# A change to a kernel

A Trainium2 kernel in raw Bass. Each change is traced through the code before it is run; then its result is given, and at the end why.

## The inputs

The reference program's inputs, by name, type and shape:

~~~text
x: float32 [32, 128, 128]
cond_1024: float32 [32, 128]
L0_cond_weight: float32 [128, 128]
L0_attn_W_qkv: float32 [128, 3072]
L0_attn_W_out: float32 [1024, 128]
L0_cond2_W_f: float32 [128, 128]
L0_cond2_b_f: float32 [128]
L0_cond2_W_i: float32 [128, 128]
L0_cond2_b_i: float32 [128]
L0_cond2_W_h: float32 [128, 128]
L0_cond2_b_h: float32 [128]
L0_ffn_cn_w1: float32 [128, 128]
L0_ffn_cn_b1: float32 [128]
L0_ffn_cn_w2: float32 [128, 64]
L0_ffn_cn_b2: float32 [64]
L0_ffn_cn_w3: float32 [64, 32]
L0_ffn_cn_b3: float32 [32]
L0_ffn_cn_w4: float32 [32, 1]
L0_ffn_cn_b4: float32 [1]
L0_ffn_gc_w1: float32 [128, 64]
L0_ffn_gc_b1: float32 [64]
L0_ffn_gc_w2: float32 [64, 32]
L0_ffn_gc_b2: float32 [32]
L0_ffn_gc_w3: float32 [32, 1]
L0_ffn_gc_b3: float32 [1]
L0_ffn_adaptive_range: float32 [1]
L1_cond_gate_w: float32 [384, 4]
L1_cond_gate_b: float32 [4]
L1_cond_time_w: float32 [128, 8]
L1_cond_time_b: float32 [8]
L1_cond_ew1: float32 [4, 128, 512]
L1_cond_eb1: float32 [4, 512]
L1_cond_ew2: float32 [4, 512, 128]
L1_cond_eb2: float32 [4, 128]
L1_cond_sw1: float32 [128, 512]
L1_cond_sb1: float32 [512]
L1_cond_sw2: float32 [512, 128]
L1_cond_sb2: float32 [128]
L1_attn_Wq: float32 [128, 128]
L1_attn_bq: float32 [128]
L1_attn_Wk: float32 [128, 128]
L1_attn_bk: float32 [128]
L1_attn_Wv: float32 [128, 128]
L1_attn_bv: float32 [128]
L1_attn_gamma: float32 [128]
L1_attn_beta: float32 [128]
L1_cond2_base_layer: float32 [128, 128]
L1_cond2_w1: float32 [128, 128]
L1_cond2_b1: float32 [128]
L1_cond2_w2: float32 [128, 2048]
L1_cond2_b2: float32 [2048]
L1_cond2_ln_g: float32 [128]
L1_cond2_ln_b: float32 [128]
L1_ffn_slot_init: float32 [64, 128]
L1_ffn_w1: float32 [256, 64]
L1_ffn_b1: float32 [64]
L1_ffn_w2: float32 [64, 64]
L1_ffn_b2: float32 [64]
L1_ffn_tau: float32 [1]
L1_ffn_Wih: float32 [384, 128]
L1_ffn_Whh: float32 [384, 128]
L1_ffn_bih: float32 [384]
L1_ffn_bhh: float32 [384]
L1_ffn_wq: float32 [128, 32]
L1_ffn_bq: float32 [32]
L1_ffn_wk: float32 [128, 32]
L1_ffn_bk: float32 [32]
L1_ffn_wv: float32 [128, 128]
L1_ffn_bv: float32 [128]
L1_ffn_ln_g: float32 [128]
L1_ffn_ln_b: float32 [128]
L1_ffn_wvp: float32 [128, 128]
L1_ffn_bvp: float32 [128]
L1_ffn_wo: float32 [128, 128]
L1_ffn_bo: float32 [128]
~~~

## The kernel

This version passes the check below. Parts that the changes do not touch are left out, as marked.

~~~python
from contextlib import ExitStack
import math
import numpy as np
import concourse.bass as bass
from concourse import mybir
F32 = mybir.dt.float32
F32R = mybir.dt.float32r
ALU = mybir.AluOpType
ACTF = mybir.ActivationFunctionType
AX = mybir.AxisListType
B, T, D = 32, 128, 128
N = B * T
NEG = -1e30
COLS = [
# ... lines 15 to 21 left out
    ("aq", 128), ("bq", 1), ("ak", 128), ("bk", 1), ("av", 128), ("bv", 128), ("gamma", 1), ("beta", 1),
# ... lines 23 to 38 left out
    def wait_ge(self, sem, value):
        if value > self.met.get(sem.num, 0):
            self.eng.wait_ge(sem, value)
            self.met[sem.num] = value
def build(nc, xT_d, w_d, out_d):
    ctx = ExitStack()
    with ctx:
        def sb(name, shape, dt=F32):
            return ctx.enter_context(nc.sbuf_tensor(name, shape, dt))
        def signal(name):
            return ctx.enter_context(nc.semaphore(name))
        PB = [ctx.enter_context(nc.psum_tensor(f"PB{i}", [128, 512], F32)) for i in range(8)]
        W = sb("W", [128, WIDE - FIRST])
        XF = sb("XF", [128, N])
# ... lines 53 to 58 left out
        def w(name, rows=128, a=0, b=None):
            o, c = OFF[name]
            b = c if b is None else b
            if o < FIRST:
                return W1[0:rows, o + a:o + b]
            return W[0:rows, o - FIRST + a:o - FIRST + b]
# ... lines 65 to 86 left out
        CH = 8
        def cs(tile, c, n=512):
            return tile[:, c * n:(c + 1) * n]
# ... lines 90 to 93 left out
        def over(ap, axis, shape):
            return ap.unsqueeze(axis).broadcast_to(shape)
# ... lines 96 to 101 left out
        def load_x(i):
            nc.sync.dma_start(XF[:, i * 1024:(i + 1) * 1024], xT_d[:, i * 1024:(i + 1) * 1024]).then_inc(s_x[i], 16)
# ... lines 104 to 153 left out
        through, drained = {}, {}
# ... lines 155 to 161 left out
        for v in range(NV + 3):
# ... lines 163 to 171 left out
            for s in (2 * v, 2 * v + 1):
                c, i = divmod(s - 22, 16)
# ... lines 174 to 216 left out
        def pool_xs(c):
# ... lines 218 to 220 left out
            nc.gpsimd.tensor_tensor(xs.rearrange("p (b t) -> p b t", b=2), XF[:, c * 256:(c + 1) * 256].rearrange("p (b t) -> p b t", b=2),
                                    over(ysT[:, 2 * c:2 * c + 2], 2, [128, 2, 128]), ALU.mult).then_inc(s_xs, 1)
        def pe_k(n):
            v, pr = divmod(n, 2)
# ... lines 225 to 231 left out
        def dve_qk(n):
            v, pr = divmod(n, 2)
# ... lines 234 to 252 left out
        def pe_S(u):
            v, b = divmod(u, 2)
# ... lines 255 to 322 left out
        def dve_y(j):
# ... lines 324 to 327 left out
            nc.vector.tensor_tensor(XF[:, q], bank("y", j)[:, 0:256], XF[:, q], ALU.add).then_inc(s_y, 1)
        def pe_gated(c, i):
            if i < 3:
# ... lines 331 to 334 left out
                nc.tensor.matmul(bank(kind, c)[:, :], w(("wfT", "wiT", "whT")[i]), cs(XF, c), start=True, stop=True).then_inc(s_gp, 1)
# ... lines 336 to 344 left out
        def dve_gated(c, i):
# ... lines 346 to 358 left out
            if i == 3 and c == CH - 1:
# ... lines 360 to 367 left out
            if i == 7 and c == CH - 1:
# ... lines 369 to 371 left out
            if i == 8:
                dve.wait_ge(s_gl, p + PIN)
                nc.vector.tensor_scalar(IG, IG, 1e-8, None, ALU.add).then_inc(s_gd, 1)
                if c == CH - 1:
                    dve.wait_ge(s_gl, p + PFN)
                    nc.vector.tensor_tensor(SM, cs(HF, c), FG, ALU.mult).then_inc(s_gl, 1)
            if i == 10:
# ... lines 379 to 384 left out
                if c == CH - 1:
# ... lines 386 to 453 left out
        def gate_step(s):
            c, i = divmod(s - 22, 16)
# ... lines 456 to 575 left out
                    if gate_step(s):
                        pool_gated(*gate_step(s))
        pe_attend()
        act_attend()
        dve_attend()
        pool_attend()
        scope.close()
        scratch("s3", 4096, 18432)
        later = ExitStack()
        ctx.callback(later.close)
        HR = later.enter_context(nc.sbuf_tensor("HR", [128, 4096], F32, side="right"))
        EH1, EL1, EH2, EL2 = rr(2048), rr(2048), rr(2048), rr(2048)
        SH1, SL1, SH2, SL2 = rr(512), rr(512), rr(512), rr(512)
        XH, XL = [rr(512) for _ in range(3)], [rr(512) for _ in range(3)]
        HH = [rr(512) for _ in range(5)]
        HL = [rr(512) for _ in range(5)]
        ar03, b4h2 = sm(1), sm(1)
        H1 = [ar(1024) for _ in range(4)]
        H2 = [HR[:, i * 512:(i + 1) * 512] for i in range(4)]
        H3 = [HR[:, i * 512:(i + 1) * 512] for i in range(4, 8)]
        hs, ws, psm, agg = sm(32), sm(32), sm(32), sm(96)
        R = 32
        aeT, hT, mhalf = sm(32), sm(32), sm(4)
        dg = sm(128)
        st6, mv6, r6 = sm(6), sm(2), sm(1)
        G4 = [cs(H1[p], s) for p in range(2) for s in range(2)]
        YT = [cs(H1[2], s) for s in range(2)]
        sc, tmod, lg, wbc = sm(4), sm(8), sm(4), sm(128)
        s1, cmp1, cmp2, rank = sm(1), sm(16), sm(16), sm(4)
        s_set3 = signal("cpl_setup")
        s_h1, s_tw, s_h2, s_h3, s_h4 = signal("h1"), signal("twist"), signal("h2"), signal("h3"), signal("h4")
        s_g1, s_twc, s_g2, s_g3, s_tn = signal("g1"), signal("twisted"), signal("g2"), signal("g3"), signal("tn")
        s_cp, s_cu, s_ct, s_cs, s_x2 = signal("cpl"), signal("cpl_u"), signal("cpl_t"), signal("cpl_s"), signal("x2")
        s_ptw, s_pxs, s_ag = signal("cpl_tw"), signal("x_plus_s"), signal("agg")
        s_ad, s_adl, s_adm, s_hid = signal("adapt_dve"), signal("adapt_pool"), signal("adapt_mm"), signal("hidden")
        s_sph, s_spl = signal("split_hi"), signal("split_lo")
        s_xh, s_xl = signal("xh"), signal("xl")
        s_up, s_ge, s_hha, s_hhd = signal("up"), signal("gelu"), signal("hh_act"), signal("hh_dve")
        s_lop, s_lod, s_dn, s_ty, s_pa = signal("hl_pool"), signal("hl_dve"), signal("down"), signal("down_out"), signal("acc")
# ... lines 615 to 621 stand in the diff
        AGG = {16: [(0, 0), (0, 1)], 22: [(1, 0), (1, 1)], 23: [(2, 0), (2, 1)], 24: [(3, 0), (3, 1)]}
        through3, drained3 = {}, ([], [])
        def passes3(key, sem, value, side=0):
            through3[key] = side, len(drained3[side])
            drained3[side].append((sem, value))
        def plan3():
            for t in range(19):
                if 1 <= t < 4:
                    passes3(("ctx0", t - 1), s_cxa, t)
                for p, y, st in turn_steps(t):
                    m = 4 * y + p
                    if p == 3:
                        plan_small(t)
                    for s in range(2):
                        if st == 0:
                            passes3(("h1", m, s), s_g1, 2 * m + s + 1)
                            if y == 0:
                                passes3(("tw", m, s), s_twc, 2 * p + s + 1, 1)
                        if st == 3:
                            passes3(("h4", m, s), *used(m, s), 1)
                    if st == 1:
                        passes3(("h2", m), s_g2, m + 1)
                    if st == 2:
                        passes3(("h3", m), s_g3, m + 1)
        def used(m, s):
            return (s_cs, 2 * m + s + 1) if m < 8 else (s_x2, 2 * (m - 8) + s + 1)
        def plan_small(t):
            if t == 6:
                passes3("adT", s_ad, 6)
            if t == 7:
                passes3("adm", s_hid, 1)
            if 4 <= t < 7:
                passes3(("ctx", t - 4), s_cxa, t + 1)
        plan3()
        def bank3(key):
            side, n = through3[key]
            return PB[4 * side + n % 4]
        def pe_drained3(key):
            side, n = through3[key]
# ... lines 661 to 719 left out
        def dve_couple(p, y, st, steps=range(4)):
# ... lines 721 to 744 left out
            for s, cp in enumerate(cps if 3 in steps else ()):
# ... lines 746 to 749 left out
                else:
                    dve.wait_ge(s_pxs, c + 1)
                    nc.vector.tensor_tensor(cs(XF, c), cp, cs(XF, c), ALU.add).then_inc(s_x2, 1)
        def pool_couple(p, y, st):
# ... lines 754 to 762 left out
            if y == 1:
                for s in range(2):
                    pool.wait_ge(s_cs, 2 * m + s + 1)
                    nc.gpsimd.tensor_tensor(cs(XF, 2 * p + s), cs(XF, 2 * p + s), cs(S, s), ALU.add).then_inc(s_pxs, 1)
        def dve_agg(p, s):
            c = 2 * p + s
            xb = v4(cs(XF, c))
# ... lines 770 to 772 left out
            t.then_inc(s_ag, 1)
# ... lines 774 to 816 left out
        JOBS = [(0, 4), (1, 4), (2, 4)] + [(c, x) for c in range(2) for x in range(4)] + \
               [(c, x) for c in range(2, CH) for x in ((4, 0, 1, 2, 3) if c > 2 else range(4))]
        NJ = len(JOBS)
        LEN = {0: 512, 1: 352, 2: 344, 3: 512, 4: 512}
        def last_job(c):
            return max(n for n in range(NJ) if JOBS[n][0] == c)
        def added(n):
            return sum(x < 4 for c, x in JOBS[:n + 1])
        def tokens(ap, x):
# ... lines 826 to 831 left out
        for n in range(NJ):
# ... lines 833 to 841 left out
        def act_part(c):
# ... lines 843 to 845 left out
            nc.scalar.activation(XH[c % 3], cs(XF, c), ACTF.Copy).then_inc(s_xh, 1)
        def dve_part(c):
# ... lines 848 to 850 left out
            nc.vector.tensor_tensor(XL[c % 3], cs(XF, c), XH[c % 3], ALU.subtract).then_inc(s_xl, 1)
        def pe_up(n, k):
# ... lines 853 to 855 left out
            pe.wait_ge(s_xl, c + 1)
# ... lines 857 to 860 left out
            pe_pair3(PB[k][:, 0:LEN[x]], wh[:, columns(x, k)], wl[:, columns(x, k)], tokens(XH[c % 3], x), tokens(XL[c % 3], x)).then_inc(s_up, 1)
        def act_up(n, k):
            c, x = JOBS[n]
            b1 = w("eb1", 128, x * 4 + k, x * 4 + k + 1) if x < 4 else w("sb1", 128, k, k + 1)
# ... lines 865 to 870 left out
            nc.scalar.activation(G4[k][:, 0:L], PB[k][:, 0:L], ACTF.Gelu_apprx_tanh, bias=b1).then_inc(s_ge, 1)
            if on_act(n, k):
                act.wait_ge(s_gd, 7 * NGD + GFIN)
                act.wait_ge(s_dn, g - 4)
                act.wait_ge(s_ge, g + 1)
                nc.scalar.activation(HH[g % 5][:, 0:L], G4[k][:, 0:L], ACTF.Copy).then_inc(s_hha, 1)
        def dve_up(n, k):
            L, g = LEN[JOBS[n][1]], 4 * n + k
            dve.wait_ge(s_dn, g - 4)
# ... lines 880 to 884 left out
        def pe_down(n, k):
# ... lines 886 to 889 left out
            if k == 0:
                if n < 2:
                    pe_after_couple(p)
                pe.wait_ge(s_ty, n - 1)
# ... lines 894 to 896 left out
            nc.tensor.matmul(PB[p][:, 0:L], wh, HL[i][:, 0:L], start=False, stop=k == 3).then_inc(s_dn, 1)
        def dve_down(n, k):
# ... lines 899 to 902 left out
            dve.wait_ge(s_dn, 4 * n + 4)
            if x == 4:
                nc.vector.tensor_scalar(cs(HF, c), PB[4 + j][:, 0:L], w("sb2"), None, ALU.add).then_inc(s_ty, 1)
# ... lines 906 to 910 left out
            nc.vector.scalar_tensor_tensor(YT[j][:, 0:L].rearrange("p (b t) -> p b t", b=4), PB[4 + j][:, 0:L].rearrange("p (b t) -> p b t", b=4),
                                           w("eb2", 128, x, x + 1), over(wbc[:, x * 32 + 4 * c:x * 32 + 4 * c + 4], 2, [128, 4, L // 4]),
                                           ALU.add, ALU.mult).then_inc(s_ty, 1)
        def dve_add(n):
# ... lines 915 to 919 left out
            dve.wait_ge(s_ty, n + 1)
# ... lines 921 to 941 left out
        def dve_gating(i):
# ... lines 943 to 945 left out
            if i == 0:
                dve.wait_ge(s_ag, 8)
# ... lines 948 to 1010 left out
        def pe_query(c, out):
            nc.tensor.matmul(out[:, :], w("aq"), cs(HF, c), start=True, stop=True).then_inc(s_qp, 1)
        def act_query(c, out, QT):
            if c:
                act.wait_ge(s_q[(c - 1) % 2], spreads(c - 1))
            act.wait_ge(s_qp, c + 1)
            nc.scalar.activation(QT, out[:, :], ACTF.Relu, bias=w("bq")).then_inc(s_qt, 1)
# ... lines 1018 to 1033 left out
        def parts_before(n):
            if n == 1:
                return [2]
            return [JOBS[n][0] + 1] if n < NJ and 2 <= JOBS[n][0] < CH - 1 and JOBS[n][1] == 2 else []
        def gate7_steps(t):
            return {0: range(3, 7), 1: range(7, 11), 2: range(11, 15)}.get(t, ())
        def pe_layers():
# ... lines 1041 to 1058 left out
            for n in range(NJ + 1):
                for k in range(4):
# ... lines 1061 to 1064 left out
                    if AHEAD.get((n, k)) == 1:
                        pe_keysum(0, PB[7])
                        pe.wait_ge(s_qt, 1)
                        pe_key(0, PB[6])
                    if n < NJ:
                        pe_up(n, k)
                    if n and 4 * n + k < 4 * NJ + 3:
# ... lines 1072 to 1074 left out
        def act_layers():
# ... lines 1076 to 1092 left out
            for n in range(NJ + 1):
                for c in parts_before(n):
                    act_part(c)
                for k in range(4):
# ... lines 1097 to 1101 left out
                    if n < NJ:
                        act_up(n, k)
        def dve_layers():
# ... lines 1105 to 1125 left out
                            dve_couple(p, y, st)
            for n in range(NJ + 1):
                for c in parts_before(n):
                    dve_part(c)
                for k in range(4):
                    if AHEAD.get((n, k)) == 2:
                        dve_key(0, PB[7], RAW[1])
                    if n < NJ:
                        dve_up(n, k)
                    if n == 0 and k:
                        dve_couple(3, 2, 4, [(0,), (2,), (3,)][k - 1])
                    if n > 1 and k == 0:
                        dve_add(n - 2)
                    for a in AGG.get(19 + 4 * n + k, ()):
                        dve_agg(*a)
                    if n and n < NJ:
                        dve_down(n - 1, k)
                    if (n, k) in GATING:
                        dve_gating(GATING[(n, k)])
        def pool_layers():
            nc.gpsimd.memset(mhalf, -0.5).then_inc(s_adl, 1)
            nc.gpsimd.memset(cmp1[0:R, 0:4], math.e).then_inc(s_gte, 1)
            pool.wait_ge(s_pv, NV)
            for t in range(19):
                for p, y, st in turn_steps(t):
                    if p == 3:
                        pool_adapt(t)
                    pool_couple(p, y, st)
                if 4 <= t < 14:
                    pool_split(t - 4)
            for i in range(7):
                pool_gating(i)
            for job, tile in ((10, QS[0][:, :]), (13, KR[0][:, :]), (16, QS[1])):
                pool.wait_ge(s_dn, 4 * job)
                nc.gpsimd.memset(tile, 0.0).then_inc(s_qz, 1)
            pool.wait_ge(s_dn, 4 * 19)
            pool.wait_ge(s_cu, 24)
            nc.gpsimd.memset(HX, 0.0).then_inc(s_hx, 1)
            pool.wait_ge(s_hid, 1)
# ... lines 1165 to 1170 stand in the diff
            sp_spread(RAW[0], QS[0], s_q[0])
            sp.wait_ge(s_kx, 1)
            sp_spread(RAW[1], KR[0], s_kd[0])
        RAW = [w("ew1", 128, i * 512, (i + 1) * 512) for i in range(2)]
        HX = XT[:, 2048:4096]
        hx4 = HX.rearrange("p (r b s) -> p r b s", r=8, b=32)
        s_hx = signal("hidden_spread")
        later.close()
        QS = [later.enter_context(nc.sbuf_tensor("QS0", [128, 2048], F32, side="right")), w("ew2")]
        KR = [later.enter_context(nc.sbuf_tensor("KR0", [128, 2048], F32, side="right")), None]
        pe_layers()
        act_layers()
        dve_layers()
        pool_layers()
        sp_layers()
        scope.close()
        scratch("s5", 22720)
        QT, KT = ar(512), ar(512)
        X2 = [ar(512) for _ in range(2)]
        VT = [ar(128) for _ in range(2)]
        VY = [ar(512) for _ in range(3)]
        SS5 = [ar(512) for _ in range(6)]
        PT5 = [ar(512) for _ in range(8)]
        OT5 = [ar(512) for _ in range(2)]
        XA = ar(256).rearrange("p (b r) -> p b r", r=8)
        KR[1] = ar(2048)
        XBP = [ar(128) for _ in range(2)]
        ar(4096)
        LN = [ar(512) for _ in range(2)]
        GG = [ar(512) for _ in range(2)]
        ar(1984)
        def place(at, cols):
            return area["AR"][:, at:at + cols]
        mx5 = [sm(4) for _ in range(6)]
        rc5 = [sm(16) for _ in range(2)]
        xsum, qm, iqm, rstd = sm(32), sm(32), sm(32), sm(32)
        lmean = xsum
        mv = sm(64)
        m3 = mv.rearrange("p (q s) -> p q s", s=2)
        bns = [sm(6) for _ in range(2)]
        smean, b1e = sm(1), sm(1)
        isq8 = float(1.0 / np.sqrt(8))
        s_S5, s_mx5, s_sub, s_ex5 = signal("S5"), signal("max5"), signal("less_max5"), signal("exp5")
        s_T5, s_cp5, s_pv5, s_ov = signal("T5"), signal("pt5"), signal("pv5"), signal("vy_zero")
        s_o5, s_oT, s_nd, s_na, s_nb = signal("o5"), signal("o5T"), signal("norm5"), signal("norm5_add"), signal("norm5_stats")
        s_vm, s_vt, s_vy, s_xT, s_xc, s_xm = signal("v5"), signal("v5_bias"), signal("vy"), signal("x2T"), signal("x2_rows"), signal("masks")
        s_ln = signal("ln_applied")
        s_fac, s_facd = signal("factor_mm"), signal("factors")
# ... lines 1219 to 1237 stand in the diff
            drained5[first].append((sem, value))
        def plan_aside(what, c):
            if what == "query":
                passes5(("q", c), 4, s_qt, c + 1)
            if what == "key":
# ... lines 1243 to 1249 stand in the diff
                passes5(("f", c), 6, s_facd, c + 1)
            if what == "gamma":
                passes5(("T", c), 6, s_fd, 3 * c + 1)
            if what == "select":
# ... lines 1254 to 1262 stand in the diff
                passes5(("p", u), 4, s_cp5, u + 1)
        def plan5():
            passes5(("x", 0), 6, s_xc, 1)
# ... lines 1266 to 1281 stand in the diff
            for u in range(U - 4, U):
                plan_T5(u)
                if u == U - 4:
                    passes5(("o", NB5 - 2), 4, s_o5, NB5 - 1)
                if u == U - 3:
                    plan_aside("gamma", 6)
            passes5(("oT", NB5 - 2), 6, s_nd, 4 * (NB5 - 2) + 4)
            plan_aside("select", 6)
            passes5(("o", NB5 - 1), 4, s_o5, NB5)
            passes5(("oT", NB5 - 1), 6, s_nd, 4 * (NB5 - 1) + 4)
            plan_aside("add", 6)
            for what in FINISH.values():
                plan_aside(what, 7)
        plan5()
        def bank5(key):
            first, n = through5[key]
            return PB[first + n % 2]
        def pe_drained5(key):
            first, n = through5[key]
            if n >= 2:
                pe.wait_ge(*drained5[first][n - 2])
        def score5(u, h):
            return PB[h][:, u % 4 * 128:u % 4 * 128 + 128]
        def pe_S5(q):
            c, b = q // 4, q % 4
            pe.wait_ge(s_q[c % 2], spreads(c))
            pe.wait_ge(s_kd[c % 2], spreads(c))
            pe.wait_ge(s_mx5, 16 * q)
            for g in range(4):
                o = g * 512 + b * 128
                for h in range(4):
                    r = slice(32 * h, 32 * h + 32)
                    mm = nc.tensor.matmul(score5(g, h), QS[c % 2][r, o:o + 128], KR[c % 2][r, o:o + 128], start=True, stop=True)
            mm.then_inc(s_S5, 1)
        def dve_max5(u):
            r = u % 6
            dve.wait_ge(s_T5, u - 5)
            dve.wait_ge(s_S5, u // 4 + 1)
            for h in range(4):
# ... lines 1321 to 1328 left out
        def act_exp5(u):
            r = u % 6
            act.wait_ge(s_sub, u + 1)
            nc.scalar.activation(SS5[r], SS5[r], ACTF.Exp).then_inc(s_ex5, 1)
        def pe_T5(u):
            pe_drained5(("p", u))
            pe.wait_ge(s_ex5, u + 1)
            for h in range(4):
                hl = slice(h * 128, (h + 1) * 128)
                mm = nc.tensor.transpose(bank5(("p", u))[:, hl], SS5[u % 6][:, hl], ident)
            mm.then_inc(s_T5, 1)
        def act_pt5(u):
            act.wait_ge(s_pv5, u // 4 - 1)
            act.wait_ge(s_T5, u + 1)
            nc.scalar.activation(PT5[u % 8], bank5(("p", u))[:, :], ACTF.Copy).then_inc(s_cp5, 1)
# ... lines 1344 to 1378 left out
        def pool_norm5(q):
            c, b = q // 4, q % 4
            sl = cs(LN[c % 2], b, 128)
            pool.wait_ge(s_xc, c + 1)
# ... lines 1383 to 1390 left out
        def pe_v5(q):
            pe_drained5(("v", q))
            nc.tensor.matmul(bank5(("v", q))[:, 0:128], HF[:, q * 128:(q + 1) * 128], w("av"), start=True, stop=True).then_inc(s_vm, 1)
# ... lines 1394 to 1405 left out
        def pe_query5(c):
# ... lines 1407 to 1410 left out
        def pe_key5(c):
# ... lines 1412 to 1419 left out
        def pe_tokens5(c):
# ... lines 1421 to 1424 left out
        def act_tokens5(c):
            act.wait_ge(s_na, 4 * (c - 2) + 4)
            act.wait_ge(s_xT, c + 1)
            nc.scalar.activation(X2[c % 2], bank5(("x", c))[:, :], ACTF.Copy).then_inc(s_xc, 1)
        def dve_masks5(c):
            dve.wait_ge(s_xc, c + 1)
# ... lines 1431 to 1435 left out
        def sp_project(c):
            if c == 1:
                sp.wait_ge(s_qz, 4)
            sp.wait_ge(s_S5, 4 * (c - 1))
            sp.wait_ge(s_qt, c + 1)
            sp_spread(QT, QS[c % 2], s_q[c % 2])
            sp.wait_ge(s_kx, c + 1)
            sp_spread(KT, KR[c % 2], s_kd[c % 2])
        def pe_factors(i):
            out = bank5(("f", i))
            pe_drained5(("f", i))
            if i == 0:
                pe.wait_ge(s_hid, 1)
                for r in range(8):
                    mm = nc.tensor.matmul(out[:, 32 * r:32 * r + 32], w("lw2a", 128, r * 128, (r + 1) * 128), hT, start=True, stop=True)
                mm.then_inc(s_fac, 1)
            else:
                hh = i - 1
                pe.wait_ge(s_hx, 9)
                for r in range(8):
                    mm = nc.tensor.matmul(out[:, 0:128], hx4[:, r, 16 * hh:16 * hh + 16, :].rearrange("p b s -> p (b s)"),
                                          w("lw2b", 128, r * 128, (r + 1) * 128), start=r == 0, stop=r == 7)
                mm.then_inc(s_fac, 1)
        def dve_factors(i):
            out = bank5(("f", i))
            dve.wait_ge(s_fac, i + 1)
            if i == 0:
                for r in range(8):
                    t = nc.vector.tensor_scalar(XA[:, :, r:r + 1], out[:, 32 * r:32 * r + 32].unsqueeze(2), w("lb2a", 128, r, r + 1), None, ALU.add)
                t.then_inc(s_facd, 1)
            else:
                nc.vector.tensor_tensor(XBP[i - 1], out[:, 0:128], w("lb2b"), ALU.add).then_inc(s_facd, 1)
        def pe_b1(i):
            pe.wait_ge(s_b1, 2)
            pe_drained5("b1")
            for k in range(2):
                mm = nc.tensor.matmul(bank5("b1")[64 * k:64 * k + 64, 0:1], w("fw1b"), smean, start=True, stop=True)
            mm.then_inc(s_b1m, 1)
        def dve_b1(i):
            nc.vector.tensor_reduce(smean, w("slotT"), AX.X, ALU.add).then_inc(s_b1, 1)
            dve.wait_ge(s_b1, 1)
            nc.vector.tensor_scalar(smean, smean, 1.0 / 64, None, ALU.mult).then_inc(s_b1, 1)
# ... lines 1478 to 1484 stand in the diff
            pool.wait_ge(s_fl, n + 1)
# ... lines 1486 to 1494 stand in the diff
            t.then_inc(s_ln, 1)
        def pe_gamma5(c):
            pe_drained5(("T", c))
            pe.wait_ge(s_ln, c + 1)
            for b in range(4):
# ... lines 1500 to 1506 stand in the diff
            hh = c // 4
            pe.wait_ge(s_facd, 1)
            pe_drained5(("A", c))
            pe.wait_ge(s_fd, 3 * c + 1)
            nc.tensor.matmul(bank5(("A", c))[:, :], XA[:, 16 * hh:16 * hh + 16, :].rearrange("p b r -> p (b r)"), cs(XF, c),
                             start=True, stop=True).then_inc(s_fp, 1)
        def dve_select5(c):
            dve.wait_ge(s_fp, 3 * (c - 2) + 3)
            dve.wait_ge(s_fp, 3 * c + 2)
            nc.vector.tensor_tensor(v4(GG[c % 2]), v4(bank5(("A", c))[:, :]), over(w("bm16", 128, 4 * (c % 4), 4 * (c % 4) + 4), 2, [128, 4, 128]),
                                    ALU.mult).then_inc(s_fd, 1)
        def pe_add5(c):
            pe_drained5(("B", c))
            nc.tensor.matmul(bank5(("B", c))[:, :], w("base"), cs(XF, c), start=True, stop=False)
            pe.wait_ge(s_facd, 3)
            pe.wait_ge(s_fd, 3 * c + 2)
            nc.tensor.matmul(bank5(("B", c))[:, :], XBP[c // 4], GG[c % 2], start=False, stop=True).then_inc(s_fp, 1)
        def dve_add5(c):
# ... lines 1525 to 1530 stand in the diff
                    table[what](c)
        later.close()
        H1all = later.enter_context(nc.sbuf_tensor("H1", [128, 4096], F32, side="right"))
        H1s = [cs(H1all, g) for g in range(5)]
        PAIRS = [(0, 1), (2, 3), (4, 5), (6,), (7,)]
        MR = [place(14592 + 256 * c, 256) for c in range(8)]
        ATT = place(14592, 2048)
        ALPHA = place(16640, 2048)
        LG = [place(12288 + 288 * c, 288) for c in range(8)]
        XTM = place(2048, 32 * 129).rearrange("p (q d) -> p q d", d=129)
        tiles = [[place(6176 + 512 * k, 512) for k in range(5)],
                 [place(8736 + 512 * k, 512) for k in range(5)],
                 [place(at, 512) for at in (0, 512, 20736, 21248, 21760)],
                 [place(at, 512) for at in (1024, 1536, 18688, 19200, 19712)]]
        hn, wvo, bvo = place(22272, 64), place(22336, 128), place(22464, 128)
        gh = place(22592, 128)
        tinv, br, bz, nq = sm(1), sm(1), sm(1), sm(1)
        m8 = [sm(32) for _ in range(2)]
        sums = [sm(4) for _ in range(8)]
        one = sm(1)
        stats = [(sm(4), sm(4), sm(4), sm(4), sm(24), sm(8)) for _ in range(4)]
        bih, bhh = w("bih"), w("bhh")
        sc7 = float(32.0 ** -0.5)
        pairs = [slice(p * 128, (p + 1) * 128) for p in range(4)]
        slot8 = over(w("slotT"), 1, [128, 8, 64])
        s_s7p, s_s7d, s_s7m, s_s7a = signal("slot_pool"), signal("slot_setup"), signal("slot_mm"), signal("slot_act")
        s_lg, s_xt, s_at = signal("logits"), signal("tokensT"), signal("alphaT")
        s_xtm, s_rex, s_ral, s_att = signal("tokens"), signal("route_exp"), signal("alpha"), signal("att")
        s_r0, s_r1 = signal("route_top"), signal("route_alpha")
        s_lp = [signal(f"slots_mm{n}") for n in range(4)]
        s_la = [signal(f"slots_act{n}") for n in range(4)]
        s_ld = [signal(f"slots_dve{n}") for n in range(4)]
        s_ll = [signal(f"slots_pool{n}") for n in range(4)]
        s_gh = [signal(f"slots_hidden{n}") for n in range(4)]
        def b4(ap):
            return ap.rearrange("p (b s) -> p b s", b=4)
        OPENING = [("logits", 0), ("stats", NB5 - 1), ("top", 0), ("add", 6), ("top", 1), ("logits", 1), ("apply", 7), ("hidden", 3),
                   ("logits", 2), ("top", 2), ("gamma", 7), ("exp", 0), ("exp", 1), ("top", 3), ("tokens", 0), ("tokens", 1),
                   ("select", 7), ("alpha", 0), ("exp", 2), ("exp", 3), ("norm", 0), ("logits", 3), ("alpha", 1), ("norm", 1),
                   ("add", 7), ("tokens", 2), ("top", 4), ("hidden", 4), ("alpha", 2), ("top", 5)]
        BEGIN = [0, 1, 2, 3]
        ROUNDS = {0: [("steps", 0), ("norm", 2), ("alpha", 3), ("exp", 4), ("exp", 5), ("norm", 3), ("tokens", 3), ("logits", 4),
                      ("top", 6), ("turn", 0)],
                  1: [("steps", 1), ("exp", 6), ("alpha", 4), ("top", 7), ("norm", 4), ("alpha", 5), ("exp", 7), ("norm", 5),
                      ("tokens", 4), ("tokens", 5), ("turn", 1)],
                  2: [("steps", 2), ("alpha", 6), ("norm", 6), ("alpha", 7), ("norm", 7), ("tokens", 6), ("tokens", 7), ("turn", 2)],
# ... lines 1577 to 1579 left out
        def rounds():
            for what, c in OPENING:
                yield what, c, 0
            for r in range(20):
                for what, c in ROUNDS.get(r, [("steps", r)]):
                    if what == "steps":
                        for n in range(4):
                            if 3 <= r - BEGIN[n] + 3 < 18:
                                yield "step", n, r - BEGIN[n] + 3
                    else:
                        yield what, c, 0
        def pe_order():
            yield "setup", 0, 0
            for c in range(3):
                yield "hidden", c, 0
            yield from rounds()
# ... lines 1596 to 1604 left out
        def passes7(key, sem, value):
            b = ring7[turn7[0] % len(ring7)]
            turn7[0] += 1
            through7[key], before7[key] = b, last7[b]
# ... lines 1609 to 1641 left out
        def plan7():
            for what, c, i in pe_order():
# ... lines 1644 to 1650 left out
                if what == "logits":
                    for k in PAIRS[c]:
                        passes7(("lg", k), s_r0, 3 * ROUTED.index(k) + 2)
                if what == "tokens":
# ... lines 1655 to 1662 left out
        def bank7(key):
            return PB[through7[key]]
        def pe_drained7(key):
            pe.wait_ge(*before7[key])
# ... lines 1667 to 1672 left out
        def act_hidden(g):
            r = 64 * len(PAIRS[g])
            act.wait_ge(s_b1, 3)
            act.wait_ge(s_S5, NB5)
            act.wait_ge(s_hm, g + 1)
            nc.scalar.activation(H1s[g][0:r, :], bank7(("hid", g))[0:r, :], ACTF.Gelu, bias=b1e[0:r, :]).then_inc(s_h1g, 1)
        def pe_logits(g):
# ... lines 1680 to 1683 left out
            for k, c in enumerate(PAIRS[g]):
                r = slice(64 * k, 64 * k + 1)
                nc.tensor.matmul(bank7(("lg", c))[:, 0:256], one[r, :].broadcast_to([1, 128]), over(w("fb2")[r, :], 1, [1, 4, 64]),
# ... lines 1687 to 1693 left out
        def dve_top(c):
            n, lg7 = ROUTED.index(c), bank7(("lg", c))[:, 0:256]
            top8 = m8[n % 2].rearrange("p (b s) -> p b s", b=4)
            dve.wait_ge(s_lg, 1 + [c in pair for pair in PAIRS].index(True))
# ... lines 1698 to 1703 left out
        def act_exp(c):
            n = ROUTED.index(c)
# ... lines 1706 to 1708 left out
        def dve_alpha(c):
            n, al = WEIGHED.index(c), ALPHA[:, c * 256:(c + 1) * 256]
            dve.wait_ge(s_rex, ROUTED.index(c) + 1)
# ... lines 1712 to 1720 left out
        def act_norm(c):
            act.wait_ge(s_r1, 4 * WEIGHED.index(c) + 4)
# ... lines 1723 to 1726 left out
        def pe_turn(c):
            pe_drained7(("at", c))
            pe.wait_ge(s_ral, WEIGHED.index(c) + 1)
# ... lines 1730 to 1740 left out
        def act_tokens(c):
            act.wait_ge(s_pv5, NB5)
            act.wait_ge(s_xt, c + 1)
            nc.scalar.activation(XTM[:, 4 * c:4 * c + 4, 0:128], v4(bank7(("xt", c))[:, :]), ACTF.Copy).then_inc(s_xtm, 1)
        def pe_slots(n, i):
# ... lines 1746 to 1748 left out
            if i == 3:
                pe.wait_ge(s_xtm, 2 * n + 2)
                pe.wait_ge(s_s7p, 1)
                pe.wait_ge(s_ral, max(WEIGHED.index(2 * n), WEIGHED.index(2 * n + 1)) + 1)
# ... lines 1753 to 1837 left out
            if i in (16, 17):
# ... lines 1839 to 1841 left out
                for b in range(4):
                    mm = nc.tensor.transpose(bank7(("y", n, i))[:, b * 128:(b + 1) * 128], cs(cs(XF, c), b, 128), ident)
# ... lines 1844 to 1890 left out
        def dve_slots(n, i):
# ... lines 1892 to 1954 left out
            if i in (15, 16):
                c = 2 * n + i - 15
                x4 = cs(XF, c).rearrange("p (q hh t) -> p q hh t", q=2, hh=2)
# ... lines 1958 to 1966 left out
                nc.gpsimd.tensor_scalar(rs7.unsqueeze(2), m7[:, :, 1:2], 1e-5, None, ALU.add).then_inc(s_ll[n], 1)
                nc.gpsimd.tensor_scalar(dn7.unsqueeze(2), m7[:, :, 0:1], -1.0, None, ALU.mult).then_inc(s_ll[n], 1)
                pool.wait_ge(s_ll[n], 1)
                nc.gpsimd.tensor_tensor(rs7, rs7, mhalf, ALU.pow).then_inc(s_ll[n], 1)
                pool.wait_ge(s_ll[n], 3)
                nc.gpsimd.tensor_tensor(dn7, dn7, rs7, ALU.mult).then_inc(s_ll[n], 1)
        def pe_setup():
            pe_drained7("hn")
            for at, g in ((0, 2), (64, 0), (128, 1)):
                mm = nc.tensor.matmul(bank7("hn")[:, at:at + 64], w("whhT", 128, g * 128, (g + 1) * 128), w("slotT"), start=True, stop=True)
            mm.then_inc(s_s7m, 1)
            pe_drained7("vo")
            nc.tensor.matmul(bank7("vo")[:, 0:128], w("wvpT"), w("wo"), start=True, stop=True)
            nc.tensor.matmul(bank7("vo")[:, 128:256], w("bvp").broadcast_to([128, 128]), w("wo"), start=True, stop=True).then_inc(s_s7m, 1)
        def dve_setup():
            nc.vector.tensor_scalar(tinv, w("tau"), -1.0, None, ALU.mult).then_inc(s_s7d, 1)
            dve.wait_ge(s_s7d, 1)
            nc.vector.tensor_tensor(tinv, tinv, w("tau"), ALU.max).then_inc(s_s7d, 1)
            dve.wait_ge(s_s7d, 2)
            nc.vector.tensor_scalar(tinv, tinv, 0.1, None, ALU.add).then_inc(s_s7d, 1)
            dve.wait_ge(s_s7d, 3)
            nc.vector.reciprocal(tinv, tinv).then_inc(s_s7d, 1)
            for k, (dst, g) in enumerate(((br, 0), (bz, 1))):
                nc.vector.tensor_tensor(dst, bih[:, g:g + 1], bhh[:, g:g + 1], ALU.add).then_inc(s_s7d, 1)
                dve.wait_ge(s_s7d, 5 + 2 * k)
                nc.vector.tensor_scalar(dst, dst, 0.5, None, ALU.mult).then_inc(s_s7d, 1)
            nc.vector.tensor_scalar(nq, w("fbq"), -sc7, None, ALU.mult).then_inc(s_s7d, 1)
            dve.wait_ge(s_s7m, 1)
            nc.vector.tensor_scalar(hn, bank7("hn")[:, 0:64], bhh[:, 2:3], 0.5, ALU.add, ALU.mult).then_inc(s_s7d, 1)
            nc.vector.tensor_copy(gh, bank7("hn")[:, 64:192]).then_inc(s_s7d, 1)
            dve.wait_ge(s_s7m, 2)
            dve.wait_ge(s_s7a, 1)
            nc.vector.tensor_tensor(bvo, bank7("vo")[:, 128:256], w("bo"), ALU.add).then_inc(s_s7d, 1)
        def pe_attend2():
            pe.wait_ge(s_ge, 4 * NJ)
            pe_S5(0)
            pe_down(NJ - 1, 3)
            pe.wait_ge(s_qt, 1)
            pe.wait_ge(s_kt, 1)
# ... lines 2006 to 2035 stand in the diff
            pe_setup()
            pe_hidden(0)
            pe_T5(U - 4)
            pe_PV5(NB5 - 2)
            pe_hidden(1)
            pe_T5(U - 3)
            pe_gamma5(6)
            pe_T5(U - 2)
            pe_T5(U - 1)
            pe_oT(NB5 - 2)
            pe_select5(6)
            pe_PV5(NB5 - 1)
            pe_hidden(2)
            pe_oT(NB5 - 1)
            parts = {"logits": pe_logits, "hidden": pe_hidden, "tokens": pe_tokens, "turn": pe_turn,
                     "gamma": pe_gamma5, "select": pe_select5, "add": pe_add5}
            for what, c, i in rounds():
                if what == "step":
                    pe_slots(c, i)
                elif what in parts:
                    parts[what](c)
        def act_attend2():
            act.wait_ge(s_dn, 4 * NJ)
            act.wait_ge(s_kd[0], spreads(0))
            act_tokens5(0)
            beside = {"query": act_query5, "key": act_key5, "tokens": act_tokens5, "apply": act_apply5}
            for q in range(NB5):
# ... lines 2063 to 2083 stand in the diff
            nc.scalar.activation(wvo, bank7("vo")[:, 0:128], ACTF.Copy).then_inc(s_s7a, 1)
            act_o5(NB5 - 2)
            for u in (U - 3, U - 2, U - 1):
                act_pt5(u)
            act_hidden(0)
            act_o5(NB5 - 1)
            act_hidden(1)
            act_hidden(2)
            parts = {"hidden": act_hidden, "exp": act_exp, "norm": act_norm, "apply": act_apply5, "tokens": act_tokens, "turn": act_turn}
            for what, c, i in rounds():
                if what == "step":
                    act_slots(c, i)
                elif what in parts:
                    parts[what](c)
        def dve_attend2():
            dve.wait_ge(s_kd[0], spreads(0))
            for u in range(4):
                dve_max5(u)
            dve_down(NJ - 1, 3)
            dve_add(NJ - 1)
            dve.wait_ge(s_pa, added(NJ - 1))
            dve_v5(0)
            beside = {"keysum": dve_keysum5, "masks": dve_masks5, "factors": dve_factors, "b1": dve_b1,
                      "gamma": dve_gamma5, "select": dve_select5, "add": dve_add5}
            for q in range(NB5):
                if q >= 3:
                    dve_norm5(q - 3)
                if q:
                    dve_max5(4 * q)
                    dve_max5(4 * q + 1)
                if q == 1:
                    dve_masks5(0)
                step_of(beside, 4 * q)
                if q:
                    dve_max5(4 * q + 2)
                    dve_max5(4 * q + 3)
                step_of(beside, 4 * q + 1)
                if q + 1 < NB5:
                    dve_v5(q + 1)
                if q >= 3:
                    dve_stats5(q - 3)
                step_of(beside, 4 * q + 2)
                step_of(beside, 4 * q + 3)
            dve_norm5(NB5 - 3)
            dve_setup()
            dve_stats5(NB5 - 3)
            dve_gamma5(6)
            dve_norm5(NB5 - 2)
            dve_select5(6)
            dve_stats5(NB5 - 2)
            dve_norm5(NB5 - 1)
            parts = {"top": dve_top, "alpha": dve_alpha, "stats": dve_stats5, "gamma": dve_gamma5, "select": dve_select5, "add": dve_add5}
# ... lines 2136 to 2140 left out
        def pool_attend2():
            pool.wait_ge(s_dn, 4 * (last_job(6) + 2))
            nc.gpsimd.memset(KR[1], 0.0).then_inc(s_qz, 1)
            for u in range(4):
                pool_sub5(u)
            pool.wait_ge(s_pa, added(NJ - 1))
            for i in range(3):
                nc.gpsimd.memset(VY[i], 0.0).then_inc(s_ov, 1)
            for q in range(NB5 + 1):
                if q >= 3:
                    pool_norm5(q - 3)
                if 0 < q < NB5:
                    pool_sub5(4 * q)
                    pool_sub5(4 * q + 1)
                if 0 < q < NB5:
# ... lines 2156 to 2160 left out
                if 0 < q and q + 1 < NB5:
                    pool_v5(q + 1)
                step_of({"root": pool_root5}, 4 * q + 4)
            nc.gpsimd.memset(one, 1.0).then_inc(s_h1o, 1)
            pool.wait_ge(s_h1o, 1)
            pool_norm5(NB5 - 2)
            pool_norm5(NB5 - 1)
            pool_root5(7)
            pool.wait_ge(s_pv5, NB5)
# ... lines 2170 to 2173 left out
        def sp_attend2():
            sp.wait_ge(s_dn, 4 * NJ)
            for c in range(1, CH):
                sp_project(c)
            for c in range(CH):
                sp.wait_ge(s_la[c // 2], 15 + c % 2)
                nc.sync.dma_start(out_d[4 * c:4 * c + 4, :, :].rearrange("b t d -> t b d"), v4(cs(XT, c))).then_inc(s_out, 16)
            sp.wait_ge(s_out, 16 * CH)
# ... lines 2182 to 2186 left out
def pack(inp):
# ... lines 2188 to 2196 left out
    def row(name, a, rows=128):
        a = np.asarray(a).reshape(1, -1)
        put(name, np.broadcast_to(a, (rows, a.shape[1])))
# ... lines 2200 to 2217 left out
    both = np.zeros((128, 64), f)
# ... lines 2219 to 2221 left out
    both = np.zeros((64, 256), f)
# ... lines 2223 to 2232 left out
    put("gw3", np.broadcast_to(np.asarray(inp["L0_ffn_gc_w3"]), (32, 128)))
# ... lines 2234 to 2263 left out
    col("gamma", inp["L1_attn_gamma"])
    col("beta", inp["L1_attn_beta"])
# ... lines 2266 to 2306 left out
def kernel(**inputs):
# ... lines 2308 to 2311 left out
    aps = [nc.dram_tensor(n, a.shape, F32, kind="ExternalInput").ap() for n, a in arrays.items()]
# ... lines 2313 to 2316 left out
~~~

## The check

Each version is built for the chip and then run in the instruction-level simulator with its race detector on. The run must end, and the outputs must be finite and agree with the reference within bounds. A version can fail by a data race, a semaphore race, a deadlock, NaN or inf, wrong values, a read of memory that it has not written, or a refusal by the build. The simulator fills memory that was never written with NaN and refuses most reads of bytes that still belong to an earlier tile.

## Change 1, to the kernel above

~~~diff
--- before.py
+++ after.py
@@ -615,7 +615,7 @@
         s_gt, s_gtm, s_gte = signal("gating_dve"), signal("gating_mm"), signal("gating_exp")
         s_q = [signal(f"q_spread{i}") for i in range(2)]
         s_kd = [signal(f"k_spread{i}") for i in range(2)]
-        s_qp, s_qt, s_qz = signal("q_mm"), signal("q_relu"), signal("spread_zero")
+        s_qp, s_qt, s_qz, s_be = signal("q_mm"), signal("q_relu"), signal("spread_zero"), signal("beta")
         s_kp, s_kt, s_kx = signal("k_mm"), signal("k_relu"), signal("k_masked")
         def turn_steps(t):
             return [(p, *divmod(t - 1 - p, 5)) for p in range(4) if 0 <= t - 1 - p < 15]
@@ -1165,6 +1165,11 @@
             pool.wait_ge(s_hx, 1)
             for r in range(8):
                 nc.gpsimd.tensor_copy(hx4[:, r, :, r:r + 1], hT.unsqueeze(2)).then_inc(s_hx, 1)
+            pool.wait_ge(s_ag, 8)
+            for c in range(CH):
+                pool.wait_ge(s_dn, 4 * (21 + 2 * c))
+                pool.wait_ge(s_xl, c + 1)
+                nc.gpsimd.tensor_tensor(cs(XF, c), cs(XF, c), w("beta").broadcast_to([128, 512]), ALU.add).then_inc(s_be, 1)
         def sp_layers():
             sp.wait_ge(s_qz, 2)
             sp.wait_ge(s_qt, 1)
@@ -1219,19 +1224,20 @@
         s_fp, s_fd, s_fl = signal("finish_mm"), signal("finish_dve"), signal("finish_pool")
         s_b1, s_b1m, s_hm, s_h1g, s_h1o = signal("b1_dve"), signal("b1_mm"), signal("hid_mm"), signal("hid"), signal("hid_ones")
         LATE = 28
-        PROJECT = {4: "query", 6: "key", 7: "keysum", 11: "tokens", 13: "masks"}
-        FINISH = {0: "root", 1: "apply", 4: "gamma", 7: "select", 8: "add"}
+        PROJECT = {2: "query", 6: "key", 7: "keysum", 8: "tokens", 11: "masks"}
+        FINISH = {0: "root", 1: "apply", 4: "gamma", 14: "select", 18: "add"}
         def aside(s):
             c, i = divmod(s, 16)
             if c < 7 and i in PROJECT:
                 yield PROJECT[i], c + 1
-            if s in (9, 13, 14):
-                yield "factors", (9, 13, 14).index(s)
+            if s in (10, 14, 15):
+                yield "factors", (10, 14, 15).index(s)
             if s == 26:
                 yield "b1", 0
-            c, i = divmod(s - LATE, 16)
-            if 0 <= c < 7 and i in FINISH:
-                yield FINISH[i], c
+            for i, what in FINISH.items():
+                c, i = divmod(s - LATE - i, 16)
+                if 0 <= c < 7 and i == 0:
+                    yield what, c
         through5, drained5 = {}, {4: [], 6: []}
         def passes5(key, first, sem, value):
             through5[key] = first, len(drained5[first])
@@ -1243,7 +1249,7 @@
                 passes5(("ks", c), 6, s_kx, c + 1)
                 passes5(("k", c), 4, s_kt, c + 1)
             if what == "tokens":
-                passes5(("x", c), 4, s_xc, c + 1)
+                passes5(("x", c), 6, s_xc, c + 1)
             if what == "b1":
                 passes5("b1", 6, s_b1, 3)
             if what == "factors":
@@ -1254,9 +1260,12 @@
                 passes5(("A", c), 6, s_fd, 3 * c + 2)
             if what == "add":
                 passes5(("B", c), 6, s_fd, 3 * c + 3)
-        def plan_asides(s):
-            for what, c in aside(s):
-                plan_aside(what, c)
+        def plan_asides(q, kinds):
+            for s in range(4 * q, 4 * q + 4):
+                for what, c in aside(s):
+                    if what in kinds:
+                        plan_aside(what, c)
+        TURNED, MULTIPLIED = ("tokens", "gamma"), ("query", "key", "factors", "b1", "select", "add")
         NB5 = U // 4
         def plan_T5(u):
             if 0 <= u < U:
@@ -1266,16 +1275,14 @@
             passes5(("v", 0), 6, s_vt, 1)
             for q in range(NB5):
                 plan_T5(4 * q - 4)
+                plan_T5(4 * q - 3)
+                plan_asides(q, TURNED)
                 if q >= 2:
                     passes5(("o", q - 2), 4, s_o5, q - 1)
-                plan_T5(4 * q - 3)
-                plan_asides(4 * q)
-                plan_asides(4 * q + 1)
-                plan_T5(4 * q - 2)
                 if q + 1 < NB5:
                     passes5(("v", q + 1), 6, s_vt, q + 2)
-                plan_asides(4 * q + 2)
-                plan_asides(4 * q + 3)
+                plan_asides(q, MULTIPLIED)
+                plan_T5(4 * q - 2)
                 plan_T5(4 * q - 1)
                 if q >= 2:
                     passes5(("oT", q - 2), 6, s_nd, 4 * (q - 2) + 4)
@@ -1478,7 +1485,7 @@
             dve.wait_ge(s_b1m, 1)
             nc.vector.tensor_tensor(b1e, bank5("b1")[:, 0:1], w("fb1"), ALU.add).then_inc(s_b1, 1)
         def pool_root5(c):
-            q0, n = 4 * c, 5 * c
+            q0, n = 4 * c, 4 * c
             pool.wait_ge(s_nb, 2 * (q0 + 3) + 2)
             nc.gpsimd.tensor_scalar(rstd[:, q0:q0 + 4].unsqueeze(2), m3[:, q0:q0 + 4, 1:2], 1e-8, None, ALU.add).then_inc(s_fl, 1)
             nc.gpsimd.tensor_scalar(lmean[:, q0:q0 + 4].unsqueeze(2), m3[:, q0:q0 + 4, 0:1], -1.0, None, ALU.mult).then_inc(s_fl, 1)
@@ -1486,9 +1493,8 @@
             nc.gpsimd.tensor_tensor(rstd[:, q0:q0 + 4], rstd[:, q0:q0 + 4], mhalf, ALU.pow).then_inc(s_fl, 1)
             pool.wait_ge(s_fl, n + 3)
             nc.gpsimd.tensor_tensor(lmean[:, q0:q0 + 4], lmean[:, q0:q0 + 4], rstd[:, q0:q0 + 4], ALU.mult).then_inc(s_fl, 1)
-            nc.gpsimd.tensor_tensor(cs(XF, c), cs(XF, c), w("beta").broadcast_to([128, 512]), ALU.add).then_inc(s_fl, 1)
         def act_apply5(c):
-            act.wait_ge(s_fl, 5 * c + 4)
+            act.wait_ge(s_fl, 4 * c + 4)
             for b in range(4):
                 q, sl = 4 * c + b, cs(LN[c % 2], b, 128)
                 t = nc.scalar.activation(sl, sl, ACTF.Identity, bias=lmean[:, q:q + 1], scale=rstd[:, q:q + 1])
@@ -1500,7 +1506,7 @@
                 mm = nc.tensor.transpose(bank5(("T", c))[:, b * 128:(b + 1) * 128], cs(LN[c % 2], b, 128), ident)
             mm.then_inc(s_fp, 1)
         def dve_gamma5(c):
-            dve.wait_ge(s_fl, 5 * c + 5)
+            dve.wait_ge(s_be, c + 1)
             dve.wait_ge(s_fp, 3 * c + 1)
             nc.vector.scalar_tensor_tensor(cs(XF, c), bank5(("T", c))[:, :], w("gamma"), cs(XF, c), ALU.mult, ALU.add).then_inc(s_fd, 1)
         def pe_select5(c):
@@ -1525,6 +1531,9 @@
             dve.wait_ge(s_vm, 4 * c + 4)
             dve.wait_ge(s_fp, 3 * c + 3)
             nc.vector.tensor_tensor(cs(HF, c), cs(XF, c), bank5(("B", c))[:, :], ALU.add).then_inc(s_fd, 1)
+        def steps_of(table, q):
+            for s in range(4 * q, 4 * q + 4):
+                step_of(table, s)
         def step_of(table, s):
             for what, c in aside(s):
                 if what in table:
@@ -2006,30 +2015,26 @@
             pe.wait_ge(s_kx, 1)
             pe_tokens5(0)
             pe_v5(0)
-            beside = {"query": pe_query5, "key": pe_key5, "tokens": pe_tokens5, "factors": pe_factors, "b1": pe_b1,
-                      "gamma": pe_gamma5, "select": pe_select5, "add": pe_add5}
+            turned = {"tokens": pe_tokens5, "gamma": pe_gamma5}
+            multiplied = {"query": pe_query5, "key": pe_key5, "factors": pe_factors, "b1": pe_b1, "select": pe_select5, "add": pe_add5}
             for q in range(NB5):
                 if q:
                     pe_S5(q)
-                if q == 1:
-                    pe.wait_ge(s_ty, NJ)
                 if q == 4:
                     pe.wait_ge(s_pa, added(NJ - 1))
                 if q:
                     pe_T5(4 * q - 4)
+                    pe_T5(4 * q - 3)
+                steps_of(turned, q)
                 if q >= 2:
                     pe_PV5(q - 2)
-                if q:
-                    pe_T5(4 * q - 3)
-                step_of(beside, 4 * q)
-                step_of(beside, 4 * q + 1)
+                if q + 1 < NB5:
+                    pe_v5(q + 1)
+                if q == 0:
+                    pe.wait_ge(s_ty, NJ)
+                steps_of(multiplied, q)
                 if q:
                     pe_T5(4 * q - 2)
-                if q + 1 < NB5:
-                    pe_v5(q + 1)
-                step_of(beside, 4 * q + 2)
-                step_of(beside, 4 * q + 3)
-                if q:
                     pe_T5(4 * q - 1)
                 if q >= 2:
                     pe_oT(q - 2)
@@ -2063,21 +2068,20 @@
                 if q:
                     act_exp5(4 * q - 1)
                     act_pt5(4 * q - 4)
+                    act_pt5(4 * q - 3)
+                step_of(beside, 4 * q)
+                step_of(beside, 4 * q + 1)
+                act_exp5(4 * q)
                 if q >= 2:
                     act_o5(q - 2)
-                step_of(beside, 4 * q)
-                if q:
-                    act_pt5(4 * q - 3)
-                step_of(beside, 4 * q + 1)
-                act_exp5(4 * q)
-                if q:
-                    act_pt5(4 * q - 2)
                 step_of(beside, 4 * q + 2)
                 act_exp5(4 * q + 1)
                 step_of(beside, 4 * q + 3)
                 if q:
+                    act_pt5(4 * q - 2)
+                act_exp5(4 * q + 2)
+                if q:
                     act_pt5(4 * q - 1)
-                act_exp5(4 * q + 2)
             act_exp5(U - 1)
             act_pt5(U - 4)
             act.wait_ge(s_s7m, 2)
~~~

### Trace

1. Hunks in order.
- Semaphore `s_be` is added.
- `pool_layers` gains eight adds of `beta` into `cs(XF, c)`.
- `PROJECT` and `FINISH` steps move, the `factors` steps move by one, and `aside` yields a finish item when `s - LATE - i` is 16c.
- The "x" banks move from ring 4 (PB4/5) to ring 6 (PB6/7).
- `plan_asides` splits into `TURNED` and `MULTIPLIED`, and `plan5` is reordered.
- `pool_root5` drops its beta add, so `s_fl` counts 4 per chunk; `act_apply5` and `dve_gamma5` follow.
- `steps_of` is added, the PE loop is reordered with the `s_ty` wait moved to q=0, and the ACT loop is reordered.

2. Can the early beta add disturb a reader of XF? The printed layer readers are `act_part` (XH), `dve_part` (XL) and `dve_agg`. The add waits `s_ag >= 8`; the AGG table holds eight entries, one increment each. It waits `s_xl >= c + 1`, and `XL = XF - XH` comes after XH was read. Earlier writers, `s_pxs` and `s_x2`, feed those reads. `pe_tokens5` is left out. `pe_query`, `pe_v5` and the `s_vm` wait before HF is overwritten show attention working on HF, with XF the stream that gamma updates. The printed lines give no XF reader between `s_xl` and gamma.

3. Is the add ordered with its consumer? `dve_gamma5` waits `s_be >= c + 1` and then updates XF in place; `pe_select5` and `pe_add5` follow through `s_fd`. A Pool `tensor_tensor` on two SBUF inputs is the operation the removed line used, with the same operands. The load wait for `beta` stands in left-out lines.

4. Can Pool block for ever there? JOBS has 3+8+4+25 = 40 entries, so `s_dn` ends at 160. The adds want 84 for c=0, 108 for c=3 and 140 for c=7. `dve_part(7)` runs at n=33, before down job 34 completes at 140. Pool's next wait is 4*(34+2) = 144. Pool issues its `s_hx` and first three `s_qz` increments before these waits, and no printed PE down line waits on `s_be`. The loop drains.

5. The `s_fl` arithmetic: `n = 4 * c`, with increments scalar, scalar, pow, mult. Chunk 0 waits 1 and 3, and apply waits 4. Chunk 7 starts at 28 and ends at 32. This is consistent in all printed users.

6. Does the plan match PE issue order? The plan per q is p(4q-4), p(4q-3), tokens/gamma, o, v, the multiplied items, p(4q-2), p(4q-1), oT. The PE loop issues `pe_T5` twice, `steps_of(turned, q)`, `pe_PV5`, `pe_v5`, `steps_of(multiplied, q)`, `pe_T5` twice, `pe_oT`. They are identical.

7. First trip, q=0. `query` now falls at s=2, so ("q",1) takes ring 4 slot 0, PB4, with no `drained5` wait. PB4 and PB5 were the down accumulators that `dve_down` reads. `pe.wait_ge(s_ty, NJ)` stands before `steps_of(multiplied, q)`, so that read is closed. DVE reaches `s_ty` 40 after `dve_max5(0..3)`, which need S5(0), already issued. The preceding `pe_v5(1)` wants PB6, drained by `s_xc >= 1` from `act_tokens5(0)`, which ACT runs first. No cycle forms.

8. ACT then writes QT in the overlaid scratch at q=0, earlier than before. Could old G4 reads remain? `act_attend2` begins with `act.wait_ge(s_dn, 4 * NJ)`; all downs consumed HH and HL, which derive from G4. The old reads are therefore finished.

9. Ring 4 at q=1 holds p0 (PB5), p1 (PB4), k1, p2, p3. p1 waits `s_qt >= 2`, which ACT gives at step 2 of q=0. In a middle trip with a key the order is p, p, o, k, p(4q-2), p(4q-1). p(4q-2) needs o drained and p(4q-1) needs k drained. ACT does `act_o5(q - 2)`, then step 4q+2 with query or key, then `act_pt5(4q - 2)`. Each drain precedes its need.

10. Ring 6, early trips. Order is x0, v0, v1, v2, ks1, x1, v3, f0, oT0, v4, f1, f2, oT1. f1 waits oT0's `s_nd >= 4`, given by `dve_norm5(0)` at the start of DVE's q=3. f2 waits v4's `s_vt`, given by `dve_v5(4)` before DVE steps 14 and 15. oT1 waits f1's `s_facd >= 2` at step 14. DVE's `max5(15)` needs `s_T5 >= 10`, and T5(9) is issued at the head of q=3. This trip advances.

11. Does tokens at s=24, earlier in ACT, deadlock on `s_na >= 4`? That needs `pool_norm5(3)` at the head of Pool's q=6, then `dve_norm5(3)` at the head of DVE's q=6, then oT(3) issued at PE's q=5. Nothing in that chain waits on ACT's q=6 step.

12. Finish positions for c=0 are gamma s=32 (q=8), select 42 (q=10), add 46 (q=11), and gamma(1) at 48. `s_fp` and `s_fd` therefore still rise as 3c+1, 3c+2, 3c+3. At q=10, A waits x's drain by ACT; at q=11, v waits A's drain at DVE step 42, and B waits an oT drained at the head of the trip. At q=12, T waits B, drained at step 46. The last loop trip holds add(5) at 126; gamma(6) at 128, select(6) at 138 and add(6) at 142 fall outside and are issued by the unchanged tail, once each.

13. The seven moved x slots flip bank parity in both rings. `bank5` computes the parity for every printed user. How `ring7` and `last7` start is left out, so nothing is concluded from it.

14. Weighing: the riskiest new access is query(1) into PB4 at q=0, closed by `pe.wait_ge(s_ty, NJ)`. The next is the early XF write, closed by the `s_ag`, `s_xl` and `s_be` waits. No printed line yields a cycle, a miscount or an unordered pair. The forecast is a pass, with residual risk in the left-out `beta` load wait, `pe_tokens5` and the start of the last bank ring.

Verdict before the run: it passes the check (chance of passing: 77 in 100).

### Result

The version passed the check.

## Why change 1 passed

A near version failed with a data race:

~~~text
PsumBankConflict: PSUM bank conflict (core 0): DVE READ(PB4) and the earlier PE WRITE(PB4) both use PSUM bank 4, partitions 0-31, and nothing orders them: the earlier instruction is PE instruction #3948 and engine DVE is only synchronized with PE instructions through #3941.
Prior Instruction I-11384 :  PE Matmult out=[dt.float32@PB4_set:[[512, 128], [1, 512]]] in=[dt.float32@HF_set+512:[[4096, 128], [1, 512]], dt.float32@W_set+6740:[[12034, 128], [1, 128]]] start_tensor_calc=True stop_tensor_calc=True tile_size=(128, 128) tile_position=(0, 0)  update:S[q_mm]++1
[cut]
~~~

From that version to this one:

~~~diff
--- before.py
+++ after.py
@@ -2021,6 +2021,4 @@
                 if q:
                     pe_S5(q)
-                if q == 1:
-                    pe.wait_ge(s_ty, NJ)
                 if q == 4:
                     pe.wait_ge(s_pa, added(NJ - 1))
@@ -2033,4 +2031,6 @@
                 if q + 1 < NB5:
                     pe_v5(q + 1)
+                if q == 0:
+                    pe.wait_ge(s_ty, NJ)
                 steps_of(multiplied, q)
                 if q:
~~~

The riskiest place is the first trip of the PE loop. With `PROJECT = {2: "query", ...` the query for chunk 1 falls at step 2, in trip q=0. It takes the first slot of ring 4, which is PB4, and `pe_drained5` waits for nothing when n < 2. `dve_down` still reads `PB[4 + j]` for the final down jobs. The new `if q == 0: pe.wait_ge(s_ty, NJ)`, placed before `steps_of(multiplied, q)`, holds the query until all 40 jobs have been read out.

The near version kept that wait at q == 1, after the query had been issued. Its message shows this: PE instruction #3948 writes PB4 from `HF_set+512` and updates `q_mm`, which is query 1, while DVE is synchronized with PE only through #3941. The DVE instruction is not named; a read by `dve_down` of a last job is likely. The two differing hunks only move this wait.

The kernel before the change issued the query at step 4, in trip 1, behind the q == 1 wait. The rule, from the message and the Trainium skill's PSUM page, is that two engines' accesses to one bank and quadrant must be ordered.

The trace in hindsight. Step 7 decided it: the query at step 2 takes PB4 with no `drained5` wait, and `s_ty` closes it. That is what the near version's run confirms.

Step 2 is false in "The printed layer readers are `act_part` (XH), `dve_part` (XL) and `dve_agg`": `dve_couple` and `pool_couple` also read `cs(XF, c)` while updating it; the step lists them by their semaphores as writers only.

The recounted numbers hold: 40 jobs, waits 84, 108, 140 and 144, `s_fl` 28 to 32, steps 32, 42, 46, 126, 128, 138 and 142. Steps 2, 3 and 13 left `pe_tokens5`, the `beta` load wait and the start of `ring7` open; the pass settles these for the check, not for the chip.

To carry over. When a reschedule moves a first use of a PSUM bank to an earlier loop trip, look for the one-off wait that guarded the bank's previous owner and check that it still precedes that use, since a ring's own drain waits may not cover its first slots, as those of `pe_drained5` do not.
